# A change to a kernel

A Trainium2 kernel in raw Bass. Each change is traced through the code before it is run; then its result is given, and at the end why.

## The inputs

From the reference program:

~~~python
kernel_name = 'mk_vit_tower_d2_tok_img768_r4_fd49d6'
~~~

The reference program's inputs, by name, type and shape:

~~~text
x: float32 [8, 3, 64, 64]
L0_tok_W0: float32 [64, 48]
L0_tok_b0: float32 [64]
L0_tok_W1: float32 [64, 192]
L0_tok_b1: float32 [64]
L0_tok_W2: float32 [64, 768]
L0_tok_b2: float32 [64]
L0_tok_Wf: float32 [192, 192]
L0_tok_bf: float32 [192]
L0_tok_idx0: int32 [4096]
L0_tok_idx1: int32 [1024]
L0_tok_idx2: int32 [256]
L0_attn_w_in: float32 [576, 192]
L0_attn_w_out: float32 [192, 192]
L0_ffn_router_w: float32 [8, 192]
L0_ffn_w1: float32 [8, 192, 768]
L0_ffn_w2: float32 [8, 768, 192]
L1_attn_W_attn: float32 [192, 576]
L1_attn_b_attn: float32 [576]
L1_attn_P_q: float32 [192, 96]
L1_attn_P_k: float32 [192, 96]
L1_attn_P_v: float32 [192, 96]
L1_attn_W_back: float32 [96, 192]
L1_attn_W_proj: float32 [192, 192]
L1_attn_b_proj: float32 [192]
L1_ffn_Wr: float32 [8, 192]
L1_ffn_W1: float32 [8, 768, 192]
L1_ffn_b1: float32 [8, 768]
L1_ffn_W2: float32 [8, 192, 768]
L1_ffn_b2: float32 [8, 192]
L1_ffn_sW1: float32 [768, 192]
L1_ffn_sb1: float32 [768]
L1_ffn_sW2: float32 [192, 768]
L1_ffn_sb2: float32 [192]
~~~

## The kernel

This version passes the check below. Parts that the changes do not touch are left out, as marked.

~~~python
import concourse.bass as bass
import numpy as np
from concourse import mybir
from contextlib import ExitStack
F32 = mybir.dt.float32
BF16 = mybir.dt.bfloat16
# ... lines 7 to 12 stand in the diff
B, CH, IMG = 8, 3, 64
S, D = 256, 192
T = B * S
P = 128
NT = T // P
DC = D // 2
GP = 16
EMB = 64
H = 12
HD0 = D // H
DK = 96
HD1 = DK // H
E, FF = 8, 768
FC = FF // P
QMAX = 127.0
EPS = 1e-5
MAGIC = 12582912.0
HALF = 1536.0
PADDED = 3
AHEAD = 2
class Chain:
    def __init__(self, eng, sem, turn=None, each=0):
        self.eng, self.sem, self.n, self.turn, self.each = eng, sem, 0, turn, each
    def link(self, ins):
        self.n += 1
        ins.then_inc(self.sem, 1)
        self.eng.wait_ge(self.sem, self.n if self.turn is None else self.turn * self.each + self.n)
    def end(self):
        assert self.n == self.each
class Core:
    def __init__(self, nc, ctx):
        self.nc, self.ctx, self.sems, self.kept, self.done = nc, ctx, [], [], []
        self.h = self.sb("h", [P, NT, D], F32)
        self.ident = self.sb("ident", [P, P], F32)
        self.ident16 = self.sb("ident16", [P, P], F16)
        self.identb = self.sb("identb", [P, P], BF16)
        self.stats = self.sb("stats", [P, NT, 6], F32)
        self.scale = self.sb("scale", [P, 6], F32)
        self.unscale = self.sb("unscale", [P, 6], F32)
        self.peaks = self.sb("peaks", [P, 6, E], F32)
        self.peak = self.sb("peak", [P, 6], F32)
    def sb(self, name, shape, dt=F32, ctx=None):
        return (ctx or self.ctx).enter_context(self.nc.sbuf_tensor(name, shape, dt))
    def ps(self, name, shape, dt=F32, ctx=None):
        return (ctx or self.ctx).enter_context(self.nc.psum_tensor(name, shape, dt))
    def sem(self, name):
        self.sems.append(self.nc.alloc_semaphore(name))
        return self.sems[-1]
    def lasting(self, name):
        self.kept.append(self.nc.alloc_semaphore(name))
        return self.kept[-1]
    def close(self):
        self.done, self.sems = self.sems, []
    def close_from(self, first):
        self.done, self.sems = self.done + self.sems[first:], self.sems[:first]
    def retire(self):
        self.nc.clear_and_free_semaphores(self.done)
        self.done = []
    def reuse_semaphores(self, last=False):
        if last:
            self.sems += self.kept
        self.nc.clear_and_free_semaphores(self.sems)
        self.sems = []
        self.nc.all_engine_barrier()
MATRICES = ("m0_w1", "m0_w2", "m1_w1", "m1_w2", "sh_w1", "sh_w2")
class Weigher:
    def __init__(self, c, a, tag, first, last, ctx, buffers=3, stage=None, places=None):
        self.c, self.a, self.first, self.last = c, a, first, last
        self.pieces = [(m + down, e) for m in range(first, last, 2)
                       for e in range(a[MATRICES[m]].shape[0]) for down in range(2)]
        self.stage = c.sb(f"{tag}_stage", [P, buffers, 2 * FF], F32, ctx) if stage is None and places is None else stage
# ... lines 84 to 86 left out
    def piece(self, n):
        m, e = self.pieces[n]
        src = self.a[MATRICES[m]][e]
        rows, width = src.shape
        return self.places[n % len(self.places)][0:rows, 0:width], src, self.c.peaks[0:rows, m, e:e + 1]
    def load(self, sp, first=0, last=None):
        buffers = len(self.places)
        for n in range(first, len(self.pieces) if last is None else last):
# ... lines 95 to 99 left out
        src, _, out = self.piece(n)
# ... lines 101 to 103 left out
        src, _, out = self.piece(n)
# ... lines 105 to 107 left out
    def in_turn(self, i, q):
        m, e = self.first + q % 2, bass.ds(i * 2 + q // 2, 1)
        rows, width = self.a[MATRICES[m]].shape[1:]
        return (self.stage[0:rows, q, 0:width], self.a[MATRICES[m]][e].rearrange("e r w -> (e r) w"),
# ... lines 112 to 119 left out
        src, _, out = self.in_turn(i, q)
# ... lines 121 to 123 left out
    def offer(self, dve):
        m = slice(self.first, self.last)
# ... lines 126 to 128 left out
    def reduce(self, pool):
        m = slice(self.first, self.last)
        pool.wait_ge(self.peaked, 1)
        pool.partition_all_reduce(self.c.scale[:, m], self.c.peak[:, m], P, bass.bass_isa.ReduceOp.max)\
            .then_inc(self.reduced, 1)
    def scales(self, dve, link):
        m, v = slice(self.first, self.last), self.c.nc.vector
# ... lines 136 to 141 left out
class Projection:
    NAMES = ("s_w", "s_wo", "i_w", "i_wo", "s_q", "s_k", "s_v", "f_q", "f_k", "f_v", "u_s", "s_s", "f_s", "ns_s",
             "i_s", "s_a", "i_a", "u_c", "s_c", "f_c", "u_y", "s_y", "f_y", "s_x", "i_x", "s_r", "i_r")
    def __init__(self, c, a, ctx):
        self.c, self.a = c, a
        self.room = c.sb("a0_room", [P, 4, 2 * FF], F32, ctx)
# ... lines 148 to 153 left out
        self.wi = self.room[0:DC, 2, 0:3 * D].bitcast(F16).rearrange("p (k d) -> p k d", k=2)
# ... lines 155 to 166 left out
    def whole(self, dve, link, maxima):
# ... lines 168 to 174 left out
def embed(c, a, scratch, out, proj, xnT, vf, views, scale_of, weigher):
# ... lines 176 to 181 left out
    with ExitStack() as s:
# ... lines 183 to 189 left out
        views_of, at = [], 0
        for parts, outer, inner in ((P, 8, B * 12), (P, 2, B * 48), (P, B, 8 * 12), (P, B, 2 * 48), (DC, B, P),
                                    (DC, B, P), (Z, B, D)):
            views_of.append(early[0:parts, at:at + outer * inner].rearrange("p (n w) -> p n w", n=outer))
            at += outer * inner
        g1, g2, r1, r2, f1, f2, z = views_of
        w0 = c.sb("w0", [EMB, 48], F32, s)
        w1 = c.sb("w1", [DC, 2, EMB], F32, s)
        w2 = c.sb("w2", [DC, 8, EMB], F32, s)
# ... lines 199 to 230 left out
        consts = ((c.ident[:], "ident"), (w1[:], "W1"), (w2[:], "W2"), (wf[:], "Wf"), (bl[:], "bl"), (w0[:], "W0"),
# ... lines 232 to 246 left out
        with nc.Block() as block:
            @block.sync
            def _(sp):
# ... lines 250 to 256 left out
                for dst, zeros, width in ((scratch["xn"], zero[:].bitcast(F16), 2 * D), (scratch["h"], zero[:], D),
                                          (out, zero[:], D)):
                    sp.dma_start(dst[T:T + 2 * P].rearrange("(c p) d -> p c d", p=P),
                                 zeros.unsqueeze(1).to_broadcast([P, 2, width])).then_inc(cleared, 16)
# ... lines 261 to 279 left out
            def _(pool):
                pool.memset(zero[:], 0.0).then_inc(zeroed, 1)
                pool.wait_ge(indexed, 48)
                for j in range(8):
                    pool.indirect_dma_start(g1[:, j, :], None, a["p1"], bass.IndirectOffsetOnAxis(
                        ap=idx1[:, j:j + 1], axis=0)).then_inc(gathered1, 16)
                for j in range(2):
                    pool.indirect_dma_start(g2[:, j, :], None, a["p2"], bass.IndirectOffsetOnAxis(
                        ap=idx2[:, j:j + 1], axis=0)).then_inc(gathered2, 16)
                for half in range(2):
                    for j in range(GP):
                        pool.indirect_dma_start(g0[:, half, j, :], None, a["p0"], bass.IndirectOffsetOnAxis(
                            ap=idx0[:, half, j:j + 1], axis=0)).then_inc(gathered0[half], 16)
                pool.wait_ge(peaked, 1)
                pool.partition_all_reduce(peak[:, 2:8], top[:, 2:8], P, bass.bass_isa.ReduceOp.absmax)\
                    .then_inc(reduced, 1)
            @block.tensor
            def _(pe):
# ... lines 298 to 363 left out
                for j in range(2):
                    last = nc.tensor.matmul(po[0:EMB, 0, :], w1[:, j, :], f1[:, :, j * 64:(j + 1) * 64],
# ... lines 366 to 368 left out
                for j in range(8):
                    last = nc.tensor.matmul(po[0:EMB, 1, 0:P], w2[:, j, :], f2[:, :, j * 16:(j + 1) * 16],
# ... lines 371 to 494 left out
            def _(dve):
# ... lines 496 to 568 left out
                proj.whole(dve, link, po[:, 2, 3 * P:3 * P + 2])
# ... lines 570 to 607 left out
def attention0(c, a, scratch, out, proj):
    nc = c.nc
    RMAX, RABS = bass.bass_isa.ReduceOp.max, bass.bass_isa.ReduceOp.absmax
    sc, top, peak, room, wout, col = proj.sc, proj.top, proj.peak, proj.room, proj.wout, proj.col
    with ExitStack() as s:
# ... lines 613 to 626 left out
        with ExitStack() as s1:
            v16 = c.sb("a0_v16", [P, B, H, 2, S], F16, s1)
            spare = v16[:].rearrange("p b h k s -> p (b h k s)").bitcast(F32)
            ends = [0]
            for width in (2 * T, B * 2 * D, 4 * T, 2 * T, 6 * PADDED * S):
                ends.append(ends[-1] + width)
            xs = spare[0:DC, ends[0]:ends[1]].bitcast(F16).rearrange("p (r k t) -> p r k t", r=2, k=2)
# ... lines 634 to 644 left out
            early_w = c.sb("a0_early_w", [P, AHEAD, 2 * FF], F32, lent)
            weigher = Weigher(c, a, "a0n", 2, 4, lent, places=[early_w[:, n, :] for n in range(AHEAD)] +
                              [spare[:, 2 * FF * n:2 * FF * (n + 1)] for n in range(4)])
# ... lines 648 to 651 left out
            with ExitStack() as s2:
# ... lines 653 to 655 left out
                fold = c.sb("a0_fold", [P, 2, 8, P], F16, s2)
# ... lines 657 to 782 left out
                with nc.Block() as block:
# ... lines 784 to 795 left out
                    def _(act):
                        scale = act.alloc_register("a0_scale")
                        act.reg_load(scale, col["s_s"][0:1, :].bitcast(I32))
# ... lines 799 to 835 left out
            with ExitStack() as s2:
# ... lines 837 to 894 left out
                at = c.sb("a0_at", [P, 3, 2, 2, S], BF16, s2)
# ... lines 896 to 907 left out
                with nc.Block() as block:
# ... lines 909 to 914 left out
                    def _(pe):
                        def shift(i, n):
                            j = n % 3
                            pe.wait_ge(raised[j], i * 4 + n // 3)
                            for k in range(2):
                                h = 2 * (n % 6) + k
                                row = rows[:, bass.ds(i * 2 + n // 6, 1), :].to_broadcast([NR * H, 2, S])
                                nc.tensor.matmul(pt[:, j, k], sel[:, h, :], row, start=True, stop=False)
                                for kt in range(2):
                                    for qt in range(2):
                                        last = nc.tensor.matmul(
                                            pt[:, j, k, kt, qt * P:(qt + 1) * P],
                                            v16p[:, bass.ds(i * 12 + n, 1), 2 * k + qt, kt * P:(kt + 1) * P],
                                            c.ident16[:], start=False, stop=(kt == 1 and qt == 1))
                            last.then_inc(shifted, 1)
                        def mix(i, n):
# ... lines 931 to 935 left out
                            for k in range(2):
                                h = 2 * (n % 6) + k
                                for qt in range(2):
                                    for kt in range(2):
                                        last = nc.tensor.matmul(
                                            pc[:, par, qt * D + h * HD0:qt * D + (h + 1) * HD0],
                                            at[:, j, k, kt, qt * P:(qt + 1) * P],
# ... lines 943 to 974 left out
                    def _(dve):
                        v = nc.vector
                        def take(i, par):
                            for j in range(3):
                                dve.wait_ge(mixed[j], i * 4 + 2 * par + 2)
                            v.tensor_reduce(mxc[:, bass.ds(i * 2 + par, 1)], pc[:, par, 0:2 * D], AX.X, ALU.max,
                                            apply_absolute_value=True).then_inc(measured, 1)
                            v.tensor_copy(ctx0[:, bass.ds(i * 4 + 2 * par, 2), :],
                                          pc[:, par, 0:2 * D].rearrange("p (t d) -> p t d", t=2))\
                             .then_inc(taken[par], 1)
                        def turn(i):
                            for par in range(2):
                                v.tensor_copy(vnow[:, par], vi[:, bass.ds(i * 4 + 2 * par, 2), :])\
                                 .then_inc(copied, 1)
                            for n in range(12):
# ... lines 990 to 992 left out
                                v.tensor_scalar(at[:, j], e[:, j], MAGIC, MAGIC, ALU.add, ALU.subtract)\
# ... lines 994 to 1167 left out
                             .then_inc(middled, 1)
                        for k in range(2):
                            dve.wait_ge(middled, k + 1)
                            last = v.tensor_scalar(dy[:, k], y[:, k], mean[:, 0, k:k + 1], None, ALU.subtract)
                        link(last)
                        for k in range(2):
                            last = v.tensor_reduce(far[:, k:k + 1], dy[:, k], AX.X, ALU.max, apply_absolute_value=True)
                        link(last)
                        dve.wait_ge(squared, 2)
                        v.tensor_scalar(rs[:], sq[:], 1.0 / T, EPS, ALU.mult, ALU.add).then_inc(spread, 1)
                        dve.wait_ge(rooted, 1)
                        link(v.reciprocal(rs[:], rt[:]))
                        link(v.tensor_tensor(far[:], far[:], rs[:], ALU.mult))
                        v.tensor_reduce(top[0:DC, 0:1], far[:], AX.X, ALU.max).then_inc(peaked, 1)
                        dve.wait_ge(reduced, 2)
                        scale_of(link, v, peak[:, 0:1], col["s_r"])
                        link(v.reciprocal(col["i_r"], col["s_r"]))
                        v.tensor_scalar(rt[:], rs[:], col["i_r"][0:DC], None, ALU.mult).then_inc(inverted, 1)
                        dve.wait_ge(inverted, 1)
                        for k in range(2):
                            last = v.tensor_scalar(dy[:, k, 0:EARLY], dy[:, k, 0:EARLY], rt[:, k:k + 1], MAGIC,
                                                   ALU.mult, ALU.add)
                        link(last)
                        v.tensor_scalar(ri[:, :, 0:EARLY], dy[:, :, 0:EARLY], MAGIC, None, ALU.subtract)\
                         .then_inc(rdone, 1)
                        for n in range(NT // 2):
                            g, j = n // 2, 2 * (n % 2)
                            pair = slice(2 * n, 2 * n + 2)
                            dve.wait_ge(back, g + 1)
                            v.scalar_tensor_tensor(c.h[:, pair, :], pb[:, g % 2, j * D:(j + 2) * D]
                                                   .rearrange("p (t d) -> p t d", t=2), col["s_r"], c.h[:, pair, :],
                                                   ALU.mult, ALU.add).then_inc(added, 1)
                            if n >= 1:
                                dve.wait_ge(added, n)
                                for t in (2 * n - 2, 2 * n - 1):
                                    v.bn_stats(c.stats[:, t, :], c.h[:, t, :])
                        dve.wait_ge(added, NT // 2)
                        for t in (NT - 2, NT - 1):
                            last = v.bn_stats(c.stats[:, t, :], c.h[:, t, :])
                        last.then_inc(measured, 1)
                        dve.wait_ge(measured, 1)
def experts(c, a, scratch, layer, total_d, prepared=None, following=None, back=None):
    nc = c.nc
    L = f"m{layer}"
    HEAD, TAIL, ROW = P, D - P, 2 * D
    BIG, SMALL = 2 * T // (2 * P), E - 1
    MAXT = BIG + SMALL
    COLS = 2 * BIG + SMALL
    XS, GATE = 4096.0, float(2 ** 14)
    PRODUCTS = ((0, 0), (0, 1), (1, 0))
    SHARE_HIGH, SHARE_LOW = 3276.0, 0.2 * GATE - 3276.0
    NV, PARTS = 4, 3
    xn_d = scratch["xn"]
    W = 2 * FF
    with ExitStack() as s:
        xT = c.sb(f"{L}_xT", [P, 3, T], F16, s)
        w1 = c.sb(f"{L}_w1", [P, 2, E * W], F16, s)
        w2 = c.sb(f"{L}_w2", [P, 2, E * FC * D], F16, s)
        up_scale, down_scale = c.scale[:, 2 * layer:2 * layer + 1], c.scale[:, 2 * layer + 1:2 * layer + 2]
        up_unscale, down_unscale = (c.unscale[:, 2 * layer:2 * layer + 1],
                                    c.unscale[:, 2 * layer + 1:2 * layer + 2])
        unit = c.sb(f"{L}_unit", [P, 2], F32, s)
        token = c.sb(f"{L}_token", [P, COLS], I32, s)
        share = c.sb(f"{L}_share", [P, COLS], F32, s)
        owner = c.sb(f"{L}_owner", [P, MAXT], I32, s)
        b1 = c.sb(f"{L}_b1", [P, E * FC], F32, s) if layer else None
        b2 = c.sb(f"{L}_b2", [3, (E + 1) * D], BF16, s) if layer else None
        ones = c.sb(f"{L}_ones", [3, P], BF16, s) if layer else None
        xg = c.sb(f"{L}_xg", [P, 2, 2, ROW], F16, s)
        got = (c.sem(f"{L}f_got0"), c.sem(f"{L}f_got1"))
        based = c.sem(f"{L}_based")
        with ExitStack() as s1:
            stage = None if layer else c.sb(f"{L}_stage", [P, 4, W], F32, s1)
            early = c.sb(f"{L}_early", [P, 2, NT * D], F32, s1)
            xn = early[:, 0].rearrange("p (t d) -> p t d", t=NT)
            x16 = early[:, 1].bitcast(F16).rearrange("p (t d) -> p t d", t=NT)
            rw = c.sb(f"{L}_rw", [P, 2, E], F32, s1)
            rwp = c.sb(f"{L}_rwp", [P, 2, PARTS, E], BF16, s1)
            gate = c.sb(f"{L}_gate", [P, NT, 2], F32, s1)
            iota = c.sb(f"{L}_iota", [P, 2, MAXT], F32, s1)
            tri = c.sb(f"{L}_tri", [P, P], BF16, s1)
            one = c.sb(f"{L}_one", [P, P], BF16, s1)
            iota16 = c.sb(f"{L}_iota16", [P, P], F16, s1)
            empty = c.sb(f"{L}_empty", [P, COLS], F32, s1)
            names = c.sb(f"{L}_names", [P, 2 * NT], F16, s1)
            mean = c.sb(f"{L}_mean", [P, NT, 2], F32, s1)
            sd = c.sb(f"{L}_sd", [P, NT], F32, s1)
            rs = c.sb(f"{L}_rs", [P, NT], F32, s1)
            lg = c.sb(f"{L}_lg", [P, NT, E], F32, s1)
            mv = c.sb(f"{L}_mv", [P, NT, 8], F32, s1)
            mi = c.sb(f"{L}_mi", [P, NT, 8], U32, s1)
            mf = c.sb(f"{L}_mf", [P, NT, 2], F32, s1)
            oh = c.sb(f"{L}_oh", [P, 2, NT, E], F32, s1)
            both = c.sb(f"{L}_both", [P, NT + 1, E], BF16, s1)
            ex = c.sb(f"{L}_ex", [P, NT, E], F32, s1)
            den = c.sb(f"{L}_den", [P, NT], F32, s1)
            halves = c.sb(f"{L}_halves", [P, E], F32, s1)
            sums = c.sb(f"{L}_sums", [P, 4, 2, 4 + E], F32, s1)
            table = c.sb(f"{L}_table", [P, 3, E], F32, s1)
            hit = c.sb(f"{L}_hit", [P, 2, MAXT, E - 1], F32, s1)
            own = c.sb(f"{L}_own", [P, 2, MAXT], F32, s1)
            picked = c.sb(f"{L}_picked", [P, 4, 2 * NT, E], F32, s1)
            pick = c.sb(f"{L}_pick", [P, 3, 2 * NT], F32, s1)
            rank = c.sb(f"{L}_rank", [P, 2 * NT], F32, s1)
            half = c.sb(f"{L}_half", [P, 2 * NT], F32, s1)
            col = c.sb(f"{L}_col", [P, 2 * NT], F32, s1)
            single = c.sb(f"{L}_single", [P, 2 * NT], F32, s1)
            col16 = c.sb(f"{L}_col16", [P, 2 * NT], F16, s1)
            row16 = c.sb(f"{L}_row16", [P, 2 * NT], F16, s1)
            gates = c.sb(f"{L}_gates", [P, 2, NT], F32, s1)
            gate16 = c.sb(f"{L}_gate16", [P, 2, 2 * NT], F16, s1)
            rhot = (c.sb(f"{L}_rhot", [P, 2 * NT, P], F16, s1)[:] if layer else
                    following.room[:, 0:2 * NT * P].rearrange("p (m q) -> p m q", m=2 * NT))
            tvals = c.sb(f"{L}_tvals", [P, 2 * NT, NV, COLS], F16, s1)
            listf = c.sb(f"{L}_listf", [P, 2, COLS], F32, s1)
            pu = c.ps(f"{L}_pus", [P, 4, 512], F32, s1)
            pm = c.ps(f"{L}_pms", [P, 2, 512], F32, s1)
            ptx = pu[:].rearrange("p a b -> p (a b)").bitcast(F16).rearrange("p (a b) -> p a b", a=4)
            pl = pm[:, 0, 0:NT * PARTS * E].rearrange("p (t r) -> p t r", t=NT)
            pp = pm[:, 1, 0:(NT + 1) * E].rearrange("p (t e) -> p t e", t=NT + 1)
            pv = pm[:, 1, (NT + 1) * E:(NT + 1) * E + NV * COLS].rearrange("p (v n) -> p v n", v=NV)
            tokened = c.sem(f"{L}r_tokened")
            sh = Shared(c, a, early, pu, xT, b2, ones, s1) if layer else None
            stage_in = [c.sem(f"{L}_stage_in{b}") for b in range(4)]
            high, low, loaded, ready = (c.sem(f"{L}_{n}") for n in ("high", "low", "loaded", "ready"))
            (spread, rooted, normed, xhigh, xlow, turned, kept_a, kept_v, stored, rsplit, scored, chain, leveled,
             raised, chosen, placed, marked, listed) = (
                c.sem(f"{L}r_{n}") for n in ("spread", "rooted", "normed", "xhigh", "xlow", "turned", "kept_a", "kept_v",
                                             "stored", "rsplit", "scored", "chain", "leveled", "raised", "chosen",
                                             "placed", "marked", "listed"))
            def gather(pool, m):
                for j, n in enumerate((2 * m, 2 * m + 1)):
                    pool.indirect_dma_start(xg[:, m % 2, j, :], None, xn_d, bass.IndirectOffsetOnAxis(
                        ap=token[:, n:n + 1], axis=0)).then_inc(got[m % 2], 16)
            consts = [(rw[:], f"{L}_rw"), (iota[:], "iota"), (tri[:], "tri"), (one[:], "one"),
                      (iota16[:], "iota16"), (empty[:], "empty"), (names[:], "names")]
            if layer:
                consts.append((b1[:], "m1_b1"))
            LOADS = 16 * len(consts)
            PIECES = 0 if layer else 2 * E
            WIDTH = (W, FC * D)
            def piece(n):
                e, down = n // 2, n % 2
                w = WIDTH[down]
                dst = (w1, w2)[down]
                return (stage[:, n % 4, 0:w], dst[:, 0, e * w:(e + 1) * w], dst[:, 1, e * w:(e + 1) * w],
                        (up_scale, down_scale)[down])
            def load_halves(sp, e):
                for down, dst in enumerate((w1, w2)):
                    w = WIDTH[down]
                    prepared.wait_put(sp, 2 * e + down)
                    sp.dma_start(dst[:, :, e * w:(e + 1) * w],
                                 scratch["w2h" if down else "w1h"][e].rearrange("p (r w) -> p r w", r=2))\
# ... lines 1321 to 1341 left out
            with nc.Block() as block:
# ... lines 1343 to 1395 left out
                def _(pe):
# ... lines 1397 to 1423 left out
                    if layer:
                        for down, m in sh.FIRST:
                            sh.step(pe, down, m)
                    for m in range(2 * NT):
                        if m == 0:
                            pe.wait_ge(marked, 1)
                        if m == NT:
                            if layer:
                                for down, step in sh.BETWEEN:
                                    sh.step(pe, down, step)
# ... lines 1434 to 1437 left out
                    if layer:
                        for down, m in sh.THEN:
                            sh.step(pe, down, m)
# ... lines 1441 to 1494 left out
                def _(dve):
# ... lines 1496 to 1543 left out
                    def hidden(*ms):
                        for m in ms:
# ... lines 1546 to 1566 left out
                    def mark(z, at, by):
                        shape = [P, NT, COLS]
                        rows = slice(z * NT, (z + 1) * NT)
                        if at == 0:
# ... lines 1571 to 1573 left out
                        return v.tensor_tensor(tvals[:, rows, at, :], tvals[:, rows, 0, :],
# ... lines 1575 to 1679 left out
                    link(v.tensor_tensor(owner[:], own[:, 0], own[:, 1], ALU.add))
# ... lines 1681 to 1697 left out
        with ExitStack() as s1:
            xgT = c.sb(f"{L}_xgT", [P, 2, 3, 2 * P], F16, s1)
            hT = c.sb(f"{L}_hT", [P, 2, 2, FC * 2 * P], F16, s1)
            yo = c.sb(f"{L}_yo", [P, 2, 2, D], F32, s1)
            pu = c.ps(f"{L}_pu", [P, 2, 3, 512], F32, s1)
            px = c.ps(f"{L}_px", [P, 1024], F16, s1)
            py = c.ps(f"{L}_py", [P, 512], F32, s1)
            xturned, xkept, upped, acted, hhigh, out = (
                c.sem(f"{L}f_{n}") for n in ("xturned", "xkept", "upped", "acted", "hhigh", "out"))
            lowered, downed, stored = ((c.sem(f"{L}f_{n}0"), c.sem(f"{L}f_{n}1"))
                                       for n in ("lowered", "downed", "stored"))
            PASSES = ((0, 0, 0), (0, 1, 0), (2, 0, 0), (1, 0, 1), (1, 1, 1))
            ACTS = 2 if layer else 1
            pq = pu[:, MAXT % 2]
            if following:
                following.signals()
            def large(i, u):
                return not isinstance(i, int) or 2 * i + u < BIG
            def moved(i, u):
                return i * 32 + 32 if large(i, u) else 16 * BIG + 16 * ((2 * i + u - BIG) // 2 + 1)
            def columns(m):
                return (2 * m, 2 * m + 1) if m < BIG else (BIG + m,)
            with nc.Block() as block:
                @block.sync
                def _(sp):
                    if following:
                        following.load(sp)
                        for m in (MAXT - 2, MAXT - 1):
                            sp.wait_ge(stored[m % 2], moved(m // 2, m % 2))
                        for i in range(4):
                            sp.dma_start(c.h[:, 4 * i:4 * i + 4, :],
                                         total_d[512 * i:512 * (i + 1)].rearrange("(t p) d -> p t d", p=P))\
                              .then_inc(back[i], 16)
                @block.gpsimd
                def _(pool):
                    def gather(m):
                        pool.wait_ge(xturned, m - 1)
                        for j, n in enumerate(columns(m)):
                            pool.indirect_dma_start(xg[:, m % 2, j, :], None, xn_d, bass.IndirectOffsetOnAxis(
                                ap=token[:, n:n + 1], axis=0)).then_inc(got[m % 2], 16)
                    def add(m):
                        pool.wait_ge(out, m + 1)
                        if m >= 1:
                            pool.wait_ge(stored[(m - 1) % 2], moved((m - 1) // 2, (m - 1) % 2))
                        for j, n in enumerate(columns(m)):
                            pool.indirect_dma_start(
                                total_d, bass.IndirectOffsetOnAxis(ap=token[:, n:n + 1], axis=0),
                                yo[:, m % 2, j, :], None, compute_op=ALU.add).then_inc(stored[m % 2], 16)
                    if following:
                        following.clear(pool)
                    for m in range(MAXT):
                        if m + 2 < MAXT:
                            gather(m + 2)
                        if m >= 1:
                            add(m - 1)
                    add(MAXT - 1)
                    if following:
                        following.reduce(pool)
                    for m in (MAXT - 2, MAXT - 1):
                        pool.wait_ge(stored[m % 2], moved(m // 2, m % 2))
                @block.tensor
                def _(pe):
                    def turn_rows(i, u):
                        w = 2 * P if large(i, u) else P
                        pe.wait_ge(got[u], moved(i, u))
                        if not (isinstance(i, int) and i == 0 and u == 0):
                            pe.wait_ge(xkept, i * 2 + u)
                        for j in range(w // P):
                            for k in range(3):
# ... lines 1767 to 1790 stand in the diff
                                                 start=True, stop=False)
                            for q in range(FC):
# ... lines 1793 to 1808 stand in the diff
                        if loop or 2 * i + u + 1 < MAXT:
# ... lines 1810 to 1816 stand in the diff
                    step(0, 0)
                    step(0, 1)
                    with pe.Fori(1, BIG // 2 - 1) as i:
                        step(i, 0)
                        step(i, 1)
                    for m in range(BIG - 2, MAXT):
                        step(m // 2, m % 2)
                    if following:
                        following.fold(pe, pq)
                @block.scalar
                def _(act):
                    experts_of = [act.alloc_register(f"{L}_bias{u}") for u in range(2)] if layer else None
                    def hidden(i, u):
                        w = 2 * P if large(i, u) else P
                        if layer:
                            act.reg_load(experts_of[u], owner[0:1, bass.ds(i * 2 + u, 1)])
                            e = act.snap(experts_of[u], min_val=0, max_val=E - 1)
                        def high_half(n):
                            act.wait_ge(acted, (i * 6 + 3 * u + n + 1) * ACTS)
                            act.activation(hT[:, u, 0, n * 2 * w:(n + 1) * 2 * w], pu[:, u, n, 0:2 * w], ACT.Identity,
                                           scale=unit[:, 1:2]).then_inc(hhigh, 1)
                        for n in range(3):
                            act.wait_ge(upped, i * 6 + 3 * u + n + 1)
                            if layer:
                                for q in range(2):
                                    act.activation(pu[:, u, n, q * w:(q + 1) * w], pu[:, u, n, q * w:(q + 1) * w],
                                                   ACT.Relu, bias=b1[:, bass.ds(e * FC + 2 * n + q, 1)],
                                                   scale=unit[:, 0:1]).then_inc(acted, 1)
                            else:
                                act.activation(pu[:, u, n, 0:2 * w], pu[:, u, n, 0:2 * w], ACT.Gelu_apprx_tanh,
                                               scale=unit[:, 0:1]).then_inc(acted, 1)
                            if n == 0:
                                act.wait_ge(downed[u], i)
                            else:
                                high_half(n - 1)
                        high_half(2)
                    hidden(0, 0)
                    hidden(0, 1)
                    hidden(1, 0)
                    hidden(1, 1)
                    with act.Fori(2, BIG // 2) as i:
                        for u in range(2):
                            hidden(i, u)
                    for m in range(BIG, MAXT):
                        hidden(m // 2, m % 2)
                    if following:
                        following.high(act, pq)
                @block.vector
                def _(dve):
                    v = nc.vector
                    def rows(i, u):
                        w = 2 * P if large(i, u) else P
                        dve.wait_ge(xturned, i * 2 + u + 1)
                        if not isinstance(i, int) or i > 0:
                            dve.wait_ge(upped, i * 6 + 3 * u - 3)
                        v.tensor_copy(xgT[:, u, :, 0:w], px[:, 0:3 * w].rearrange("p (k t) -> p k t", k=3))\
                         .then_inc(xkept, 1)
                    def hidden(i, u):
                        w = 2 * P if large(i, u) else P
                        for n in range(3):
                            third = slice(n * 2 * w, (n + 1) * 2 * w)
                            dve.wait_ge(hhigh, i * 6 + 3 * u + n + 1)
                            last = v.scalar_tensor_tensor(hT[:, u, 1, third], pu[:, u, n, 0:2 * w], unit[:, 1:2],
                                                          hT[:, u, 0, third], ALU.mult, ALU.subtract)
                        last.then_inc(lowered[u], 1)
                    def result(i, u):
# ... lines 1883 to 1885 left out
                        for j in range(2 if large(i, u) else 1):
                            n = i * 4 + 2 * u + j if large(i, u) else BIG + 2 * i + u
                            last = v.tensor_scalar(yo[:, u, j, :], py[:, j * D:(j + 1) * D],
                                                   share[:, bass.ds(n, 1)], None, ALU.mult)
                        last.then_inc(out, 1)
                    def step(i, u):
                        loop = not isinstance(i, int)
                        if loop or 2 * i + u + 2 < MAXT:
                            rows(i + 1, u)
                        if loop or 2 * i + u + 1 < MAXT:
# ... lines 1896 to 1902 left out
                    with dve.Fori(1, BIG // 2 - 1) as i:
                        step(i, 0)
                        step(i, 1)
                    for m in range(BIG - 2, MAXT):
# ... lines 1907 to 1909 left out
class Shared:
    XS = 4096.0
    PRODUCTS = ((0, 0), (0, 1), (1, 0))
    PASSES = ((0, 0, 0), (0, 1, 0), (2, 0, 0), (1, 0, 1), (1, 1, 1))
# ... lines 1914 to 1919 left out
    def __init__(self, c, a, early, pu, xT, b2, ones, ctx):
        self.c, self.a, self.nc, self.pu, self.xT, self.b2, self.ones = c, a, c.nc, pu, xT, b2, ones
        self.stage = c.sb("sh_stage", [P, 2, 2 * FF], F32, ctx)
        self.w1 = c.sb("sh_w1", [P, 2, 2 * FF], F16, ctx)
        self.w2 = c.sb("sh_w2", [P, 2, FC * D], F16, ctx)
        self.bb = c.sb("sh_bb", [E + 1, D + 3], F32, ctx)
        self.bbp = c.sb("sh_bbp", [E + 1, 3, D], BF16, ctx)
        self.b1 = c.sb("sh_b1", [P, FC], F32, ctx)
        self.unit = c.sb("sh_unit", [P, 5], F32, ctx)
        places = (early[:, 0], self.stage[:].rearrange("p a b -> p (a b)"), early[:, 1])
        self.hT = [place.bitcast(F16).rearrange("p (r q t) -> p r q t", r=2, t=self.CHUNK) for place in places]
        self.up_unit, self.hidden_scale, self.total_scale, self.each_scale, self.result_unit = (
            self.unit[:, i:i + 1] for i in range(5))
        self.py = c.ps("sh_py", [P, 2, 512], F32, ctx)
# ... lines 1934 to 1938 left out
        self.matrices = ((self.stage[:, 0, :], self.w1, c.scale[:, 4:5]),
                         (self.stage[:, 1, 0:FC * D], self.w2, c.scale[:, 5:6]))
# ... lines 1941 to 1983 left out
    def step(self, pe, down, m):
        if down:
            self.down(pe, m)
        else:
            self.up(pe, m)
    def up(self, pe, m):
        n, q = m // FC, m % FC
# ... lines 1991 to 1994 left out
        for z, (k, wpart, tail) in enumerate(self.PASSES):
            last = self.nc.tensor.matmul(
                self.pu[:, m % 4, :], self.w1[:, wpart, tail * FF + q * P:tail * FF + (q + 1) * P],
                self.xT[:, k, n * self.CHUNK:(n + 1) * self.CHUNK], start=(z == 0), stop=(z == len(self.PASSES) - 1))
        last.then_inc(self.upped, 1)
    def down(self, pe, t):
        n, j = t // 4, t % 4
        if j == 0:
            pe.wait_ge(self.hlow, FC * (n + 1))
        if t == 0:
            pe.wait_ge(self.wlow, 2)
            pe.wait_ge(self.placed, 48)
        if t >= 2:
            pe.wait_ge(self.added, t - 1)
        out = self.py[:, t % 2, 0:D]
        self.nc.tensor.matmul(out, self.ones[:], self.b2[:, E * D:], start=True, stop=False)
        for q in range(FC):
            for hpart, wpart in self.PRODUCTS:
                last = self.nc.tensor.matmul(out, self.hT[n % 3][:, hpart, q, j * P:(j + 1) * P],
                                             self.w2[:, wpart, q * D:(q + 1) * D], start=False,
                                             stop=(q == FC - 1 and hpart == 1))
        last.then_inc(self.downed, 1)
    def relu(self, act, m):
# ... lines 2018 to 2020 left out
        act.activation(self.pu[:, m % 4, :], self.pu[:, m % 4, :], ACT.Relu, bias=self.b1[:, m % FC:m % FC + 1],
                       scale=self.up_unit).then_inc(self.acted, 1)
    def high(self, act, m):
        n, q = m // FC, m % FC
# ... lines 2025 to 2031 left out
    def low(self, dve, m):
        n, q = m // FC, m % FC
# ... lines 2034 to 2041 left out
class Halves:
    WIDTH = (2 * FF, FC * D)
    COUNT, FRONT, RAW, PARTS = 2 * E, 7, 4, 3
    def __init__(self, c, a, scratch, ctx):
        self.c, self.a, self.scratch = c, a, scratch
        self.raw = c.sb("hv_raw", [P, self.RAW, 2 * FF], F32, ctx)
        self.parts = c.sb("hv_parts", [P, self.PARTS, 2, 2 * FF], F16, ctx)
# ... lines 2049 to 2082 left out
class Folded:
    PARTS = 3
    KS = PARTS * HD1
    def __init__(self, c, a, ctx):
# ... lines 2087 to 2094 left out
        self.room = c.sb("a1_room", [P, 8 * H * 32 + 12 * DK], F16, ctx)
# ... lines 2096 to 2147 left out
    def reduce(self, pool):
        pool.wait_ge(self.wpeaked, 1)
        pool.partition_all_reduce(self.wscale, self.top[:, 2:3], P, bass.bass_isa.ReduceOp.max)\
# ... lines 2151 to 2180 left out
def attention1(c, a, scratch, weights, back):
# ... lines 2182 to 2184 left out
    VW = PARTS * HD1 + 1
# ... lines 2186 to 2190 left out
    with ExitStack() as s:
# ... lines 2192 to 2195 left out
        with ExitStack() as s1:
            qs = c.sb("a1_qs", [P, GROUPS, T], F16, s1)
            ks = c.sb("a1_ks", [P, GROUPS, T], F16, s1)
            with ExitStack() as s2:
# ... lines 2200 to 2204 left out
                xs = c.sb("a1_xs", [DC + 1, 2, 2, T], F16, s2)
                him = c.sb("a1_him", [P, 3, 512], F16, s2)
# ... lines 2207 to 2218 left out
                with nc.Block() as block:
# ... lines 2220 to 2238 left out
                    def _(pe):
# ... lines 2240 to 2249 left out
                        def project(i):
                            pe.wait_ge(xlow, 2 * i + 2)
                            for z in range(EACH):
# ... lines 2253 to 2258 left out
                                if z < 2 * GROUPS:
                                    r, g = z // GROUPS, z % GROUPS
                                    for k in range(2):
                                        K = DC + k
                                        for wpart, xpart in PRODUCTS:
                                            last = nc.tensor.matmul(
                                                pq[:, n % 4, :],
                                                wch[0:K, wpart, k, r, 4 * g:4 * g + 4, :].rearrange("p h d -> p (h d)"),
                                                xs[0:K, xpart, k, i * 512:(i + 1) * 512],
                                                start=(k == 0 and wpart == xpart), stop=(k == 1 and wpart == 1))
                                else:
                                    for j in range(4):
                                        t = 4 * i + j
                                        for k in range(2):
                                            K = DC + k
                                            for wpart, xpart in PRODUCTS:
                                                last = nc.tensor.matmul(
                                                    pq[:, n % 4, j * DK:(j + 1) * DK],
                                                    xs[0:K, xpart, k, t * P:(t + 1) * P], wc1[0:K, wpart, k, 2 * DK:3 * DK],
                                                    start=(k == 0 and wpart == xpart), stop=(k == 1 and wpart == 1))
# ... lines 2279 to 2380 left out
            with ExitStack() as s2:
                neg = c.sb("a1_neg", [P, B, 2, H], F32, s2)
                parts = c.sb("a1_parts", [P, B, 2, 4, PARTS, GROUPS], F16, s2)
                rows = c.sb("a1_rows", [PARTS * H, T], F16, s2)
# ... lines 2385 to 2404 left out
                with ExitStack() as s3:
# ... lines 2406 to 2412 left out
                    def bank(part):
                        img0, img1 = SPANS[part]
                        return pa[0:PARTS * H, HOMES[part]].rearrange("r a b -> r (a b)").bitcast(F16)[
# ... lines 2416 to 2529 left out
                hl = c.sb("a1_hl", [P, 4, 2, HG, 3 * P], F16, s2)
# ... lines 2531 to 2540 left out
                with nc.Block() as block:
# ... lines 2542 to 2546 left out
                    def _(pe):
# ... lines 2548 to 2564 left out
                        def mix(i, n):
# ... lines 2566 to 2570 left out
                            for hh in range(HG):
                                h = HG * (n % 4) + hh
                                for qt in range(2):
                                    first = (qt * 6 + h % 6) * VW
                                    for kt in range(qt + 1):
                                        blk = qt if kt == 0 else 2
                                        for r in range(2):
                                            last = nc.tensor.matmul(
                                                pc[:, n // 2 % 2, first:first + VW],
# ... lines 2580 to 2614 left out
                    def _(dve):
# ... lines 2616 to 2627 left out
                        def take(i, m):
# ... lines 2629 to 2638 left out
                            out = cx[:, bass.ds(i * 4 + 2 * (m // 2), 2), 6 * j:6 * j + 6, :]
# ... lines 2640 to 2642 left out
                        def turn(i):
                            for img in range(2):
                                v.tensor_copy(vnow[:, img], vp[:, bass.ds(i * 4 + 2 * img, 2), :, :])\
# ... lines 2646 to 2715 left out
def interpolation(n_in, n_out):
# ... lines 2717 to 2722 left out
    np.add.at(m, (low, np.arange(n_out)), 1.0 - w)
    np.add.at(m, (high, np.arange(n_out)), w)
    return m
def layout(i):
# ... lines 2727 to 2751 left out
    def by_row(w):
        return w.reshape(-1, FC, P, D).transpose(0, 2, 1, 3).reshape(-1, P, FC * D)
# ... lines 2754 to 2757 left out
    f["m1_b1"] = i["L1_ffn_b1"].reshape(E, FC, P).transpose(2, 0, 1).reshape(P, E * FC)
    f["sh_w1"] = stacked(i["L1_ffn_sW1"].T[None])
    f["sh_w2"] = by_row(i["L1_ffn_sW2"].T[None])
    f["sh_b1"] = i["L1_ffn_sb1"].reshape(FC, P).T
# ... lines 2762 to 2793 left out
SCRATCH = {"rows": ((36, T), F16), "qk": ((2 * D, T), BF16), "qk0": ((2 * D, PADDED * S), F32), "xn": ((T + 2 * P, 2 * D), F16), "h": ((T + 2 * P, D), F32),
           "w1h": ((E, P, 4 * FF), F16), "w2h": ((E, P, 2 * FC * D), F16)}
# ... lines 2796 to 2807 left out
~~~

## The check

Each version is built for the chip and then run in the instruction-level simulator with its race detector on. The run must end, and the outputs must be finite and agree with the reference within bounds. A version can fail by a data race, a semaphore race, a deadlock, NaN or inf, wrong values, a read of memory that it has not written, or a refusal by the build. The simulator fills memory that was never written with NaN and refuses most reads of bytes that still belong to an earlier tile.

## Change 1, to the kernel above

~~~diff
--- before.py
+++ after.py
@@ -7,6 +7,7 @@
 F16 = mybir.dt.float16
 I32 = mybir.dt.int32
 U32 = mybir.dt.uint32
+U8 = mybir.dt.uint8
 ALU = mybir.AluOpType
 ACT = mybir.ActivationFunctionType
 AX = mybir.AxisListType
@@ -1767,24 +1768,40 @@
                                 last = nc.tensor.transpose(px[:, k * w + j * P:k * w + (j + 1) * P],
                                                            xg[:, u, j, k * P:(k + 1) * P], c.ident16[:])
                         last.then_inc(xturned, 1)
+                    w1_bytes = w1[:].rearrange("p r w -> p (r w)").bitcast(U8)
+                    w2_bytes = w2[:].rearrange("p r w -> p (r w)").bitcast(U8)
+                    w1_at = nc.lookup_mloc(w1).addr + 2 * (P - 1)
+                    w2_at = nc.lookup_mloc(w2).addr
+                    def up_place(wpart, tail, q):
+                        return 2 * (wpart * E * W + tail * FF + q * P)
+                    def down_place(wpart, q):
+                        return 2 * (wpart * E * FC * D + q * D)
+                    def up_addresses(e):
+                        for q in range(FC):
+                            for _, wpart, tail in PASSES:
+                                pe.compute_val(e * (2 * W) + (up_place(wpart, tail, q) + w1_at))
+                    def down_addresses(e):
+                        for q in range(FC):
+                            for wpart in range(2):
+                                pe.compute_val(e * (2 * FC * D) + (down_place(wpart, q) + w2_at))
                     def up(i, u, e):
                         w = 2 * P if large(i, u) else P
+                        up_addresses(e)
                         pe.wait_ge(xkept, i * 2 + u + 1)
-                        w1e = w1[:, :, bass.ds(e * W, W)]
                         for q in range(FC):
                             for n, (k, wpart, tail) in enumerate(PASSES):
                                 last = nc.tensor.matmul(
                                     pu[:, u, q // 2, (q % 2) * w:(q % 2 + 1) * w],
-                                    w1e[:, wpart, tail * FF + q * P:tail * FF + (q + 1) * P],
+                                    w1_bytes[:, bass.ds(e * (2 * W) + up_place(wpart, tail, q), 2 * P)].bitcast(F16),
                                     xgT[:, u, k, 0:w], start=(n == 0), stop=(n == len(PASSES) - 1))
                             if q % 2 == 1:
                                 last.then_inc(upped, 1)
                     def down(i, u, e):
                         w = 2 * P if large(i, u) else P
+                        down_addresses(e)
                         pe.wait_ge(lowered[u], i + 1)
                         if not (isinstance(i, int) and i == 0 and u == 0):
                             pe.wait_ge(out, i * 2 + u)
-                        w2e = w2[:, :, bass.ds(e * FC * D, FC * D)]
                         for j in range(w // P):
                             if layer:
                                 nc.tensor.matmul(py[:, j * D:(j + 1) * D], ones[:], b2[:, bass.ds(e * D, D)],
@@ -1793,16 +1810,23 @@
                                 for hpart, wpart in PRODUCTS:
                                     last = nc.tensor.matmul(
                                         py[:, j * D:(j + 1) * D], hT[:, u, hpart, q * w + j * P:q * w + (j + 1) * P],
-                                        w2e[:, wpart, q * D:(q + 1) * D],
+                                        w2_bytes[:, bass.ds(e * (2 * FC * D) + down_place(wpart, q), 2 * D)]
+                                        .bitcast(F16),
                                         start=(not layer and q == 0 and wpart == hpart),
                                         stop=(q == FC - 1 and hpart == 1))
                         last.then_inc(downed[u], 1)
                     experts_of = [pe.alloc_register(f"{L}_expert{u}") for u in range(2)]
+                    small_of = [pe.alloc_register(f"{L}_small{m}") for m in range(SMALL)]
                     def expert(i, u):
-                        pe.reg_load(experts_of[u], owner[0:1, bass.ds(i * 2 + u, 1)])
-                        return bounded(u)
-                    def bounded(u):
-                        return pe.snap(experts_of[u], min_val=0, max_val=E - 1)
+                        if large(i, u):
+                            pe.reg_load(experts_of[u], owner[0:1, bass.ds(i * 2 + u, 1)])
+                        return bounded(i, u)
+                    def bounded(i, u):
+                        register = experts_of[u] if large(i, u) else small_of[2 * i + u - BIG]
+                        return pe.snap(register, min_val=0, max_val=E - 1)
+                    def load_small(*ms):
+                        for m in ms:
+                            pe.reg_load(small_of[m], owner[0:1, BIG + m:BIG + m + 1])
                     def step(i, u):
                         i1, u1 = (i, 1) if u == 0 else (i + 1, 0)
                         loop = not isinstance(i, int)
@@ -1810,7 +1834,11 @@
                             up(i1, u1, expert(i1, u1))
                         if loop or 2 * i + u + 2 < MAXT:
                             turn_rows(i + 1, u)
-                        down(i, u, bounded(u))
+                        if not loop and 2 * i + u == BIG - 2:
+                            load_small(0, 1, 2, 3)
+                        if not loop and 2 * i + u == BIG - 1:
+                            load_small(4, 5, 6)
+                        down(i, u, bounded(i, u))
                     turn_rows(0, 0)
                     up(0, 0, expert(0, 0))
                     turn_rows(0, 1)
~~~

### Trace

1. The diff, hunk by hunk.
- Hunk 1 adds the name `U8`.
- Hunk 2 adds flat byte views `w1_bytes`, `w2_bytes`, the addresses `w1_at`, `w2_at`, the helpers `up_place`, `down_place`, and `pe.compute_val` calls ahead of the waits in `up` and `down`. It removes `w1e`, `w2e`, and the stationary operand of `up` becomes a byte slice cast to F16.
- Hunk 3 makes the moving operand of `down` a byte slice cast to F16. It adds seven registers `small_of`, makes `expert` load only for large tiles, gives `bounded` two arguments, and adds `load_small`, which reads `owner[0:1, 8:15]`.
- Hunk 4 calls `load_small(0, 1, 2, 3)` in step m = 6 and `load_small(4, 5, 6)` in step m = 7, each before `down`.
No wait, increment, PSUM slice or `start`/`stop` flag changes.

2. Constants. T = 2048, BIG = 4096 // 256 = 16, SMALL = 7, MAXT = 23, COLS = 39, W = 1536, FC = 6, D = 192. Step 1 assumed BIG = 8. With BIG = 16, `load_small` reads `owner[0:1, 16:23]`, and the calls fall in steps m = 14 and m = 15.

3. The `up` operand. `w1` is `[P, 2, 12288]` F16, a row of 49152 bytes. The old element offset was wpart·12288 + e·1536 + tail·768 + q·128, for 128 elements. The new byte offset is `e * (2 * W) + 2 * (wpart * E * W + tail * FF + q * P)`, for 256 bytes. Is that exactly twice the old one?
- e = 0, wpart = 0, tail = 0, q = 0: bytes 0 to 256, elements 0 to 128.
- e = 3, wpart = 1, tail = 0, q = 2: old 12288 + 4608 + 256 = 17152; new 9216 + 2·12544 = 34304 = 2·17152.
- e = 7, wpart = 1, tail = 1, q = 5: 21504 + 2·(12288 + 768 + 640) = 48896, ending at 49152, the row's end.
The same elements are read, and the bound `max_val=E - 1` keeps the last slice inside the row.

4. The `down` operand. `w2` is `[P, 2, 9216]` F16, a row of 36864 bytes. Old element offset: wpart·9216 + e·1152 + q·192, for 192 elements. New: `e * 2304 + 2 * (wpart * 9216 + q * 192)`, for 384 bytes.
- e = 2, wpart = 0, q = 1: old 2496, new 4608 + 384 = 4992.
- e = 7, wpart = 1, q = 5: 16128 + 20352 = 36480, ending at 36864.
Both match. After `.bitcast(F16)` the shapes are `[128, 128]` and `[128, 192]`, F16 in SBUF, which are the operands TensorE had before.

5. Alignment. The Trainium skill, "SBUF — State Buffer", states that an operand must start at a multiple of its element size and that a register-held start is not checked. Every term here is even: 3072·e, 2304·e, and the leading `2 *` in both place functions. An F16 tensor starts on an even byte, so every start is aligned.

6. `w1_at` carries an extra `2 * (P - 1)` = 254 bytes and `w2_at` does not. Could that shift a read? Both names appear only inside `pe.compute_val(...)`, whose result is dropped. The matmul operands are built from `w1_bytes` and `w2_bytes` without them. The 254 bytes point at the last of 128 columns, which fits an address precomputed for the weight load, but the Trainium skill does not say how the builder matches cached values. On the printed lines, a value that matches is the same number, and one that does not match goes unused.

7. Moving `up_addresses(e)` and `down_addresses(e)` ahead of the waits. They use only the snapped `e` and touch no SBUF or PSUM. The `reg_load` in `expert` was already evaluated as an argument before `up` began. The waits on `xkept`, `lowered[u]` and `out` still come before the matmuls, so the ordering against VectorE is what it was.

8. Register per tile. Is each `small_of[k]` loaded before its first snap?
- Step m = 13 (i = 6, u = 1, inside `Fori(1, 7)`): i is not an int, so `large` is true; `up(7, 0)` loads `experts_of[0]` from `owner` column 14.
- m = 14: `up(7, 1)` is tile 15, large, and loads `experts_of[1]`. Then `load_small(0, 1, 2, 3)` reads columns 16 to 19. `down(7, 0)` snaps `experts_of[0]`, which still holds column 14.
- m = 15: `up(8, 0)` is tile 16, small, and snaps `small_of[0]`, loaded in m = 14. Then `load_small(4, 5, 6)` reads columns 20 to 22. `down(7, 1)` snaps `experts_of[1]`, column 15.
- m = 18: `up` of tile 19 uses `small_of[3]`; `down` of tile 18 uses `small_of[2]`.
- m = 19: `up` of tile 20 uses `small_of[4]`, loaded in m = 15.
- m = 21: `up` of tile 22 uses `small_of[6]`. m = 22: no `up`; `down` uses `small_of[6]`.
Tile m gets column BIG + (m − BIG) = m, the column the old `bass.ds(i * 2 + u, 1)` read. The highest is 22 of MAXT = 23. Steps 0 and 1 are static but trigger neither load.

9. The earlier read of `owner`. Its writer is `link(v.tensor_tensor(owner[:], own[:, 0], own[:, 1], ALU.add))`, all 23 columns, in the routing block before this one. `owner` lives in the outer stack `s`. No printed line writes it in this block, and the unchanged `expert(0, 0)` reads the same write at the block's start, earlier than either `load_small`. Whatever orders that first read also orders the later ones on the same queue.

10. Stale values. `down(i, u, bounded(i, u))` takes a fresh `snap`, and `down_addresses` computes from that snap. In the loop `experts_of[u]` is reloaded two tiles later, after `down` of the tile that used it was issued. `small_of` is written once per layer and cannot go stale.

11. Register supply. `up_addresses` makes 30 calls with 4 distinct (wpart, tail) pairs per q, so 24 distinct values; `down_addresses` makes 12. The matmuls needed as many distinct register addresses before. Now they may be live together, next to seven more registers. The Trainium skill does not say how many registers TensorE has or when the builder frees one, so no total can be formed. Names carry `L`, so the two layers do not collide.

12. Weighing. Steps 3 and 4 show identical operands, steps 7 and 9 show unchanged ordering, and step 8 shows every small register loaded before use. The remaining exposure is a refusal by the build over registers or the cast of a dynamic byte slice, which no printed line establishes. The riskiest new access is the snap of `small_of[0]` in `up(8, 0)`, closed by `load_small(0, 1, 2, 3)` under `2 * i + u == BIG - 2`. The forecast is that this version passes.

Verdict before the run: it passes the check (chance of passing: 80 in 100).

### Result

The version passed the check. It also gave the right result on a Trainium2 chip.

## Why change 1 passed

A near version read memory that it had not written, or went out of bounds:

~~~text
RuntimeError: Attempt to read data for sbuf tensor m0_w1_000_4316 (id: 93) accessed memory that's potentially conflicting with
  - m0_w1 (line 55, 
~~~

From that version to this one (the hunks that bear on the fault; 3 others are left out):

~~~diff
--- before.py
+++ after.py
@@ -1235,11 +1236,4 @@
         ones = c.sb(f"{L}_ones", [3, P], BF16, s) if layer else None
         xg = c.sb(f"{L}_xg", [P, 2, 2, ROW], F16, s)
-        def window(name, whole, first, width, span):
-            at = c.nc.lookup_mloc(whole).addr + 2 * first
-            return c.nc.alloc_sbuf_tensor_at(f"{L}_{name}", [P, width - first % width + (E - 1) * width], F16, offset=at)
-        up_w = {(wpart, tail, q): window(f"w1_{wpart}{tail}{q}", w1, wpart * E * W + tail * FF + q * P, W, P)
-                for wpart in range(2) for tail in range(2) for q in range(FC)}
-        down_w = {(wpart, q): window(f"w2_{wpart}{q}", w2, wpart * E * FC * D + q * D, FC * D, D)
-                  for wpart in range(2) for q in range(FC)}
         got = (c.sem(f"{L}f_got0"), c.sem(f"{L}f_got1"))
         based = c.sem(f"{L}_based")
@@ -1775,6 +1769,23 @@
                                                            xg[:, u, j, k * P:(k + 1) * P], c.ident16[:])
                         last.then_inc(xturned, 1)
+                    w1_bytes = w1[:].rearrange("p r w -> p (r w)").bitcast(U8)
+                    w2_bytes = w2[:].rearrange("p r w -> p (r w)").bitcast(U8)
+                    w1_at = nc.lookup_mloc(w1).addr + 2 * (P - 1)
+                    w2_at = nc.lookup_mloc(w2).addr
+                    def up_place(wpart, tail, q):
+                        return 2 * (wpart * E * W + tail * FF + q * P)
+                    def down_place(wpart, q):
+                        return 2 * (wpart * E * FC * D + q * D)
+                    def up_addresses(e):
+                        for q in range(FC):
+                            for _, wpart, tail in PASSES:
+                                pe.compute_val(e * (2 * W) + (up_place(wpart, tail, q) + w1_at))
+                    def down_addresses(e):
+                        for q in range(FC):
+                            for wpart in range(2):
+                                pe.compute_val(e * (2 * FC * D) + (down_place(wpart, q) + w2_at))
                     def up(i, u, e):
                         w = 2 * P if large(i, u) else P
+                        up_addresses(e)
                         pe.wait_ge(xkept, i * 2 + u + 1)
                         for q in range(FC):
@@ -1782,5 +1793,5 @@
                                 last = nc.tensor.matmul(
                                     pu[:, u, q // 2, (q % 2) * w:(q % 2 + 1) * w],
-                                    up_w[wpart, tail, q][:, bass.ds(e * W, P)],
+                                    w1_bytes[:, bass.ds(e * (2 * W) + up_place(wpart, tail, q), 2 * P)].bitcast(F16),
                                     xgT[:, u, k, 0:w], start=(n == 0), stop=(n == len(PASSES) - 1))
                             if q % 2 == 1:
@@ -1799,14 +1811,21 @@
                                     last = nc.tensor.matmul(
                                         py[:, j * D:(j + 1) * D], hT[:, u, hpart, q * w + j * P:q * w + (j + 1) * P],
-                                        down_w[wpart, q][:, bass.ds(e * FC * D, D)],
+                                        w2_bytes[:, bass.ds(e * (2 * FC * D) + down_place(wpart, q), 2 * D)]
+                                        .bitcast(F16),
                                         start=(not layer and q == 0 and wpart == hpart),
                                         stop=(q == FC - 1 and hpart == 1))
                         last.then_inc(downed[u], 1)
                     experts_of = [pe.alloc_register(f"{L}_expert{u}") for u in range(2)]
+                    small_of = [pe.alloc_register(f"{L}_small{m}") for m in range(SMALL)]
                     def expert(i, u):
-                        pe.reg_load(experts_of[u], owner[0:1, bass.ds(i * 2 + u, 1)])
-                        return bounded(u)
-                    def bounded(u):
-                        return pe.snap(experts_of[u], min_val=0, max_val=E - 1)
+                        if large(i, u):
+                            pe.reg_load(experts_of[u], owner[0:1, bass.ds(i * 2 + u, 1)])
+                        return bounded(i, u)
+                    def bounded(i, u):
+                        register = experts_of[u] if large(i, u) else small_of[2 * i + u - BIG]
+                        return pe.snap(register, min_val=0, max_val=E - 1)
+                    def load_small(*ms):
+                        for m in ms:
+                            pe.reg_load(small_of[m], owner[0:1, BIG + m:BIG + m + 1])
                     def step(i, u):
                         i1, u1 = (i, 1) if u == 0 else (i + 1, 0)
~~~

Every weight operand of `up` and `down` reads the elements it read before, under the tensor that holds them. `w1_bytes = w1[:].rearrange("p r w -> p (r w)").bitcast(U8)` is a view of `w1`, not a new tensor. Its byte offsets are twice the old element offsets. The last slices end at 49152 bytes for `w1` and 36864 bytes for `w2`, which are the row ends.

The likeliest break was the ownership of those bytes. The near version built `up_w` with `alloc_sbuf_tensor_at` at `lookup_mloc(whole).addr + 2 * first`. Window `m0_w1_000` is therefore a second tensor of 12288 F16 elements per partition, laid over the start of `m0_w1`. The printed `piece` and `load_halves` aim their destinations at `w1` and `w2`, and no printed line writes a window. The message names this pair, likely at the first matmul of `up(0, 0, ...)`. `down_w` has the same construction, but the run stopped before showing it (not run).

The deciding rule comes from the message and the check's terms: most reads of bytes that still belong to another tile are refused, and the message shows this one was. This version takes `lookup_mloc` addresses only into `pe.compute_val`, never into an operand. Whether the windows would read correctly on a chip is not run.

The trace in hindsight. Steps 3, 4 and 8 decided it, and their numbers recount correctly. Step 1 is false in "`owner[0:1, 8:15]`" and "step m = 6 … m = 7". BIG is 16, so the columns are 16:23 and the steps are 14 and 15, as step 2 corrected.

No step stated that `w1_bytes` keeps the ownership of `w1`, which is the point the near version failed on. Step 12 named `small_of[0]` as the riskiest access instead.

Step 6 guessed the purpose of the 254 bytes. Step 9 did not name what orders the first read. Step 11 guessed that the matmuls "needed as many" addresses before. The successful build settles the doubts over register supply and the cast of a dynamic byte slice.

To carry over. When a change re-addresses an SBUF operand, check that the new name is a view of the tensor that was written and not a second tensor allocated at its address, then recount the first and last byte offsets against the row length.
